# A change to a kernel

A Trainium2 kernel in raw Bass. Each change is traced through the code before it is run; then its result is given, and at the end why.

## The kernel

This version passes the check below. Parts that the changes do not touch are left out, as marked.

~~~python
from contextlib import ExitStack
import concourse.bass as bass
from concourse import mybir
P = 128
S_LEN, D = 2048, 256
HEADS, DH = 16, 16
CH = 64
KD = D // P
TILES = S_LEN // P
GROUPS = TILES // 2
NE, TOPK, FI = 16, 4, 176
FH = FI // 2
SH_I = 2 * FI
SH_K = -(-SH_I // P)
EPS = 1e-5
# ... lines 16 to 18 left out
VALID = 3 * HALF
MASKS = 2 * (CH - 1)
WIN = 3 * CH
CAP = S_LEN + P
STEPS = (S_LEN * TOPK + NE * (P - 1)) // P
ONE_V = 2 * DH
VC = ONE_V + 1
WIDE = 3
UNROLL, STEPS_RUN = 24, STEPS
# ... lines 28 to 34 stand in the diff
IDS = D + NE
HI_IN_TAIL, HI_AHEAD, LO_AHEAD = 11, 13, 5
LOW_STEPS = (0, 1, 3, 4, 5, 7, 8, 9, 11, 12, 13)
PLACES = TOPK * S_LEN
LD = 3 * 16
# ... lines 40 to 42 left out
I32 = mybir.dt.int32
# ... lines 44 to 47 left out
    eng.nop(nofuse=True)
# ... lines 49 to 55 left out
def runs(n, low, high=None):
    return not isinstance(n, int) or (n >= low and (high is None or n <= high))
class Chain:
    def __init__(self, eng, sem, base):
        self.eng, self.sem, self.base, self.k = eng, sem, base, 0
    def mark(self, ins):
        ins.then_inc(self.sem, 1)
        self.k += 1
        return self
    def wait(self, is_plain=False):
        self.eng.wait_ge(self.sem, self.base + self.k)
        if is_plain:
            plain(self.eng)
def three(eng, out, pairs):
    for i, (l_hi, l_lo, r_hi, r_lo) in enumerate(pairs):
        for j, (a, b) in enumerate(((l_hi, r_hi), (l_lo, r_hi), (l_hi, r_lo))):
            mm = eng.matmul(out, a, b, start=(i + j == 0), stop=(i == len(pairs) - 1 and j == 2))
    return mm
def inverse_std(eng, ch, mv, nw, rs, nm):
    v, y, a, b = [nw[:, i, :] for i in range(4)]
    ch.mark(eng.tensor_scalar(v, mv[:, :, 1], EPS, None, ALU.add)).wait()
    ch.mark(eng.tensor_scalar(y.bitcast(I32), v.bitcast(I32), -0.5, float(0x5F3759DF), ALU.mult, ALU.add)).wait()
    for i in range(3):
        ch.mark(eng.scalar_tensor_tensor(out=a, in0=y, scalar=-0.5, in1=y, op0=ALU.mult, op1=ALU.mult)).wait()
        ch.mark(eng.tensor_tensor(b, a, v, ALU.mult)).wait()
        to = rs[:, :] if i == 2 else y
        ch.mark(eng.scalar_tensor_tensor(out=to, in0=b, scalar=1.5, in1=y, op0=ALU.add, op1=ALU.mult)).wait()
    ch.mark(eng.scalar_tensor_tensor(out=nm[:, :], in0=mv[:, :, 0], scalar=-1.0, in1=rs[:, :], op0=ALU.mult, op1=ALU.mult))
# ... lines 84 to 107 left out
def values(eng, T, bank, g, win, halves):
    u, hT, w_hl = g % 2, T["hT"], T["w_hl"]
    for c in halves:
        mm = three(eng, bank[0:win.stop - win.start, c * D:(c + 1) * D],
# ... lines 112 to 127 left out
def load_raw(eng, A, T, low, high, loaded):
    at = slice(low, high)
    eng.dma_start(T["raw"][:, at, 0:W_GU], A["egu"][:, at].rearrange("p e k x -> p e (k x)")).then_inc(loaded, 16)
    eng.dma_start(T["raw"][0:FH, at, W_GU:W_EXP], A["ed"][:, at].rearrange("p e k x -> p e (k x)")).then_inc(loaded, 16)
def project_qkv(nc, A, T, ctx, own):
    def sb(name, shape, dt=F32):
        return ctx.enter_context(nc.sbuf_tensor(name, shape, dt))
    def pb(name, shape):
        return ctx.enter_context(nc.psum_tensor(name, shape, F32))
    def sem(name):
        return own.enter_context(nc.semaphore(name))
    def sems(name, n):
        return [sem(f"{name}{i}") for i in range(n)]
    ident, iota_e, mod, VW, K2, MM = [T[x] for x in ("ident", "iota_e", "mod", "VW", "K2", "MM")]
    mask_key, mask_qry, tri, r_hl, esc, wo_hl = [T[x] for x in ("mask_key", "mask_qry", "tri", "r_hl", "esc", "wo_hl")]
    q_scr, k_scr = T["q_scr"], T["k_scr"]
    lent_used = [0]
    def lent(*shape):
        at, size = lent_used[0], shape[0] * shape[1] * (shape[2] if len(shape) > 2 else 1)
        lent_used[0] = at + size
        flat = T["lent"][:, at:at + size]
        return flat.rearrange("p (a b) -> p a b", a=shape[0]) if len(shape) == 2 else \
            flat.rearrange("p (a b c) -> p a b c", a=shape[0], b=shape[1])
    c_in = sb("c_in", [P, KD])
    c_tmp = sb("c_tmp", [P, 4, KD])
    c_col = sb("c_col", [P, KD, P])
    wmod = lent(KD, 6 * D)
    ones_f = sb("ones_f", [P, P])
    gate_a = sb("gate_a", [P, D])
    g_tmp = sb("g_tmp", [P, 3, D])
    w_raw = lent(KD, 4 * D)
    w_hl, hT = T["w_hl"], T["hT"]
    r_raw = sb("r_raw", [P, KD, 2 * NE])
    mk_raw = sb("mk_raw", [MASKS + 1, WIN + P])
    tri_raw = sb("tri_raw", [P, 2, P])
    x_low = lent(2, 2, D)
# ... lines 164 to 178 stand in the diff
            ev.append(T["lent"][:, at:at + 4 * width].bitcast(F32R).rearrange("p (l m x) -> p l m x", l=2, m=2))
            at += 4 * width
    kc_ev = T["lent"][:, FIRST * W_EXP - 8 * CH:FIRST * W_EXP].bitcast(F32R).rearrange("p (l m x) -> p l m x", l=2, m=2)
    TH = [pb(f"TH{i}", [P, 512]) for i in range(2)]
    QB = [pb(f"QB{i}", [P, 512]) for i in range(4)]
    VB = [pb(f"VB{i}", [P, 512]) for i in range(2)]
# ... lines 185 to 207 stand in the diff
    @block.sync
    def _(eng):
        eng.dma_start(c_in[:, :], A["c"]).then_inc(c_ld, 16)
        def load_in(g):
            for c in range(2):
                first = c * (S_LEN // 2) + g * P
                eng.dma_start(x_in[g % 4][c * CH:(c + 1) * CH], A["x"][first:first + P, :].rearrange("(j q) d -> q j d", j=2)
                              ).then_inc(xin_ld[g % 4], 16)
        load_in(0)
        eng.dma_start(x_in[3][CH:P, 1, :], x_t[TILES - 1, 0]).then_inc(xin_ld[3], 16)
        eng.dma_start(ident[:, :], A["ident"]).then_inc(id_ld, 16)
        load_in(1)
        eng.wait_ge(xin_ld[1], 32)
# ... lines 221 to 223 left out
        eng.dma_start(w_raw[:, :, 3 * D:4 * D], A["wo"]).then_inc(wo_ld, 16)
# ... lines 225 to 228 left out
        eng.wait_ge(ln1_act, 2)
# ... lines 230 to 232 left out
        eng.dma_start(esc[:, 0, :], A["escale"].partition_broadcast(P)).then_inc(e_ld, 16)
        eng.dma_start(esc[:, 1, :], A["ebias"].partition_broadcast(P)).then_inc(e_ld, 16)
        eng.wait_ge(ln1_act, 4)
        load_in(4)
        eng.wait_ge(ln1_act, 6)
        load_in(5)
        def group(g, u, i):
            if g < GROUPS - 1:
# ... lines 241 to 245 left out
            if g < 2:
                eng.wait_ge(ln1_act, 2 * g + 8)
                load_in(g + 6)
            if g == GROUPS - 5:
                eng.wait_ge(qk_st[0], 32)
                load_queries(eng, T, 0, q0_ld)
            if g == GROUPS - 4:
                eng.wait_ge(kc_st, 16)
                for m in range(2):
                    load_keys(eng, T, 0, 0, m, k0_ld)
                    load_keys_ahead(eng, T, m, k0_ld)
            if g == GROUPS - 3:
                eng.wait_ge(qk_st[1], 32)
                for m in range(2):
                    load_keys(eng, T, 1, 1, m, k1_ld)
        for_groups(eng, group)
    @block.scalar
    def _(eng):
        eng.dma_start(wmod[:, :, 0:2 * D], A["wmod"][:, :, 0:2 * D]).then_inc(wm_ld[0], 16)
        eng.wait_ge(c_ld, 16)
        eng.activation(c_tmp[:, 0, :], c_in[:, :], ACT.Exp, scale=-1.0).then_inc(c_exp, 1)
        eng.wait_ge(xin_ld[0], 32)
        for j, w in enumerate(("wq", "wk", "wv")):
            eng.dma_start(w_raw[:, :, j * D:(j + 1) * D], A[w]).then_inc(w_ld, 16)
# ... lines 270 to 304 stand in the diff
                if g == 0 and j >= 2:
                    eng.activation(kc_ev[:, 0, j % 2, :].rearrange("p (c x) -> p c x", c=2), of_window(QB[j])[:, :, 0:CH],
                                   ACT.Copy)
                    eng.activation(ev[:, 0, j % 2, :].rearrange("p (c x) -> p c x", c=2), of_window(QB[j])[:, :, CH:WIN],
# ... lines 309 to 316 stand in the diff
                    eng.activation(m_raw[:, 2 * b:2 * b + 2, :].rearrange("p a d -> p (a d)"), VB[b][:, :], ACT.Copy).then_inc(vb_cp, 1)
            if runs(g, 0, GROUPS - 3):
                normalise_x(g + 2)
            if g == GROUPS - 3:
                eng.wait_ge(k_ld, 64)
                eng.wait_ge(valid_set, 5)
                eng.wait_ge(q0_ld, LD)
            if GROUPS - 3 <= g < GROUPS - 1:
                c = g - (GROUPS - 3)
                eng.activation(T["Q2"][0][:, :, c, :], T["QC"][:, :, 1, :], ACT.Copy,
                               scale=T["half"][0:VALID + 1, c:c + 1]).then_inc(T["q_spread"], 1)
            if g == GROUPS - 2:
                eng.wait_ge(k0_ld, 4 * LD)
                eng.activation(K2[2][0:VALID, :, CH:P], K2[0][0:VALID, :, CH:P], ACT.Copy).then_inc(cst, 1)
            if g < GROUPS - 1:
                keep_values(eng, T, VB[u][:, :], g)
            if g == 0:
                eng.wait_ge(v0_mm, 1)
                eng.activation(VW[0:CH, 0:HEADS, 0:2 * DH].rearrange("p h (w d) -> p w h d", w=2),
                               VB[1][0:CH, :].rearrange("p (w h d) -> p w h d", w=2, h=HEADS), ACT.Copy).then_inc(v0_ev, 1)
            if g in (1, GROUPS - 1):
                eng.wait_ge(k_ld, 64)
                eng.activation(MM[g // 2 % 2][0:MASKS, :].rearrange("p (h x) -> p h x", h=HEADS),
                               mk_raw[0:MASKS, WIN:].unsqueeze(1).broadcast_to([MASKS, HEADS, P]), ACT.Copy).then_inc(mm_set, 1)
            if g == 3:
                eng.activation(mask_key[:, :], mk_raw[:, 0:WIN], ACT.Copy).then_inc(cst, 1)
                eng.activation(mask_qry[:, :], mk_raw[0:MASKS, WIN:], ACT.Copy).then_inc(cst, 1)
                eng.activation(tri[:, :, :], tri_raw[:, :, :], ACT.Copy).then_inc(cst, 1)
            if g == 4:
# ... lines 346 to 352 stand in the diff
    def _(eng):
        eng.memset(x_in[3][0:CH, 1, :], 0.0).then_inc(no_row, 1)
        eng.memset(K2[2][VALID:VALID + 1, :, CH:P].bitcast(F32), 0.0).then_inc(valid_set, 1)
        eng.memset(K2[2][VALID:VALID + 1, :, 0:CH].bitcast(F32), -BIG).then_inc(valid_set, 1)
        eng.memset(T["QC"][VALID:VALID + 1, :, :, :].bitcast(F32), 1.0).then_inc(valid_set, 1)
        for par in range(2):
            eng.memset(K2[par][VALID:VALID + 1, :, :].bitcast(F32), 0.0).then_inc(valid_set, 1)
        eng.wait_ge(valid_set, 5)
# ... lines 361 to 389 stand in the diff
    @block.vector
    def _(eng):
        def f(ap):
            return ap.bitcast(F32)
        eng.memset(ones_f[:, :], 1.0).then_inc(c_dve, 1)
        ch = Chain(eng, c_dve, 1)
        eng.wait_ge(c_exp, 1)
        ch.mark(eng.tensor_scalar(c_tmp[:, 1, :], c_tmp[:, 0, :], 1.0, None, ALU.add)).wait()
        ch.mark(eng.reciprocal(c_tmp[:, 2, :], c_tmp[:, 1, :])).wait()
# ... lines 399 to 480 stand in the diff
                eng.wait_ge(r_hi, 1)
# ... lines 482 to 487 stand in the diff
                    eng.tensor_tensor(kc[1].rearrange("p (c x) -> p c x", c=2), of_window(QB[j])[:, :, 0:CH],
                                      f(kc[0].rearrange("p (c x) -> p c x", c=2)), ALU.subtract)
                    eng.tensor_tensor(lo.rearrange("p (c x) -> p c x", c=2), of_window(QB[j])[:, :, CH:WIN],
# ... lines 491 to 500 stand in the diff
                eng.tensor_tensor(wo_hl[:, :, 1, :], w_raw[:, :, 3 * D:4 * D], f(wo_hl[:, :, 0, :]), ALU.subtract).then_inc(wo_lo, 1)
        for_groups(eng, group)
    @block.tensor
    def _(eng):
        def modulation(b, bank):
            for k in range(KD):
# ... lines 507 to 536 stand in the diff
                    eng.wait_ge(qk_lo, 4 * g + j - 3)
                cols = slice((j // 2) * D + (j % 2) * P, (j // 2) * D + (j % 2) * P + P)
                if j < 2 or g:
                    dst = QB[j][:, 0:2 * P].rearrange("p (c x) -> p c x", c=2)
                    src = [[hT[:, u, k, hl, :, CH:WIN] for hl in range(2)] for k in range(KD)]
                else:
# ... lines 543 to 551 stand in the diff
            if g == 0:
                eng.wait_ge(vb_cp, 2)
                eng.wait_ge(w_lo, 3)
            elif g == 1:
                eng.wait_ge(v0_ev, 1)
            elif g < GROUPS - 1:
                eng.wait_ge(v_ev, 2 * g - 2)
            if g < GROUPS - 1:
                values(eng, T, VB[u], g, slice(CH, WIN), (0, 1)).then_inc(v_mm, 1)
            if g == 0:
                values(eng, T, VB[1], g, slice(0, CH), (0, 1)).then_inc(v0_mm, 1)
        for_groups(eng, group)
def attention_and_routing(nc, A, T, ctx, own):
    def sb(name, shape, dt=F32):
        return ctx.enter_context(nc.sbuf_tensor(name, shape, dt))
    def pb(name, shape):
        return ctx.enter_context(nc.psum_tensor(name, shape, F32))
    def sem(name):
        return own.enter_context(nc.semaphore(name))
    def sems(name, n):
        return [sem(f"{name}{i}") for i in range(n)]
    ident, iota_e, mod, VW, QC, K2, MM = [T[x] for x in ("ident", "iota_e", "mod", "VW", "QC", "K2", "MM")]
    mask_key, mask_qry, tri, r_hl, esc, wo_hl = [T[x] for x in ("mask_key", "mask_qry", "tri", "r_hl", "esc", "wo_hl")]
# ... lines 575 to 578 left out
    ln_st = sb("ln2_st", [P, 2, 6])
    ln_mv = sb("ln2_mv", [P, 2, 2])
    ln_nw = sb("ln2_nw", [P, 4, 2])
    ln_rs = sb("ln2_rs", [P, 2])
    ln_nm = sb("ln2_nm", [P, 2])
# ... lines 584 to 589 left out
    xn2 = sb("xn2", [P, 2, D])
    h2t = sb("h2t", [P, 2, D])
# ... lines 592 to 608 left out
    h2, slot_u, disp = T["h2"], T["slot_u"], T["disp"]
    count, steps_c, pad_i, step_i = T["count"], T["steps_c"], T["pad_i"], T["step_i"]
    X, Y = pb("X", [P, 512]), pb("Y", [P, 512])
    SB = [pb(f"SB{i}", [P, 512]) for i in range(2)]
    TB = [pb(f"TB{i}", [P, 512]) for i in range(2)]
    O = pb("O", [P, 2, 512])
# ... lines 615 to 620 left out
    ln2_dve, ln2_act, ln2_mod, h2_ready = [sem(x) for x in ("ln2_dve", "ln2_act", "ln2_mod", "h2_ready")]
# ... lines 622 to 629 left out
    def q2_of(n, t):
        return T["Q2_early"] if n == 1 else Q2[t]
    def slots(p):
        return slice(4, 6) if p == PAIRS - 1 else slice(2 * (p % 2), 2 * (p % 2) + 2)
    def modulate(eng, p, sent):
# ... lines 635 to 647 stand in the diff
        k_of = [onehot[:, par, :, k, :] for k in range(TOPK)]
        eng.wait_ge(r_pool, RP_OPS * g + RP_OPS)
        eng.wait_ge(r_dve, R_OPS * g + R_OPS)
        c.mark(eng.tensor_tensor(rw[:, 0], rt[:, 7, :, :], esc[:, 0:1, :].broadcast_to([P, 2, NE]), ALU.mult)).wait(True)
        c.mark(eng.tensor_scalar(rw[:, 1], rw[:, 0], 1.0, None, ALU.add)).wait()
        c.mark(eng.tensor_tensor(h2[:, slots(g), D:IDS], mask_e[:, par].bitcast(F32), rw[:, 1], ALU.mult))
        c.mark(eng.tensor_tensor(pl[:, 0], k_of[1], k_of[3], ALU.add))
        c.mark(eng.tensor_tensor(pl[:, 1], k_of[2], k_of[3], ALU.add)).wait(True)
        c.mark(eng.tensor_tensor(pl[:, 2], pl[:, 0], T["ids"][:, bass.ds(n, 2)].unsqueeze(2).broadcast_to([P, 2, NE]), ALU.add)).wait()
        c.mark(eng.tensor_tensor(pl[:, 0], pl[:, 2], pl[:, 1], ALU.add)).wait(True)
        c.mark(eng.tensor_tensor(pl[:, 2], pl[:, 0], pl[:, 1], ALU.add)).wait(True)
        c.mark(eng.tensor_copy(h2[:, slots(g), IDS:HW].bitcast(U32), pl[:, 2]))
        assert c.k == RP_OPS
# ... lines 661 to 739 left out
    def _(eng):
# ... lines 741 to 748 left out
        def normalise_x1(p, u):
            eng.wait_ge(ln2_dve, L2_OPS * (p + 1))
            if runs(p, 1):
                eng.wait_ge(ln2_mod, p)
            for a in range(2):
                eng.activation(xn2[:, a, :], x1[:, 2 * u + a, :], ACT.Identity, bias=ln_nm[:, a:a + 1],
                               scale=ln_rs[:, a:a + 1]).then_inc(ln2_act, 1)
        def h2_hi(p):
            eng.wait_ge(th2_mm, p + 1)
            eng.activation(h2T[:, 0], X[:, :].rearrange("p (a k x) -> p a k x", a=2, k=KD), ACT.Copy).then_inc(h2T_hi, 1)
        def router_exp(g, part):
            if part == 0:
                eng.wait_ge(r_mm, g + 1)
                v = X[:, 0:4 * NE].rearrange("p (a u x) -> p a u x", a=2, u=2)
                eng.activation(rt[:, 0, :, :], v[:, :, 0, :], ACT.Exp, scale=-1.0).then_inc(r_act, 1)
# ... lines 764 to 766 left out
        def spread(n, t, c, count):
# ... lines 768 to 771 left out
            eng.activation(q2_of(n, t)[:, :, c, :], QC[:, :, 1 - t % 2, :], ACT.Copy, scale=half[0:VALID + 1, c:c + 1]).then_inc(q_spread, 1)
        def exps(n, q):
# ... lines 774 to 776 left out
            eng.activation(prob[:, q, :], TB[q % 2][:, :], ACT.Exp, scale=SCALE).then_inc(exp_done, 1)
        def keys_on(g, m):
            if g == 1:
                eng.wait_ge(T["k1_ld"], 2 * LD)
            else:
                eng.wait_ge(keys_ld[m], LD * (g - 1))
            hs = slice(m * HEADS // 2, (m + 1) * HEADS // 2)
# ... lines 784 to 790 stand in the diff
        eng.wait_ge(mt_cp, 1)
        eng.dma_start(MM[0][MASKS:MASKS + 1, :].bitcast(F32).rearrange("o (h x) -> o h x", h=HEADS),
                      mT[:, 0, :].bitcast(F32)).then_inc(mm_ld[0], 16)
        keep_values(eng, T, O[:, 1, :], GROUPS - 1)
# ... lines 795 to 850 left out
        eng.nop(nofuse=True).then_inc(r_pool, RP_OPS)
# ... lines 852 to 892 left out
    def _(eng):
        def f(ap):
            return ap.bitcast(F32)
# ... lines 896 to 923 left out
        def moments(m, tm, p):
            a = tm % 2
            ch = Chain(eng, ln2_dve, L2_OPS * p + 2 * a)
            if runs(p, 1) or a:
                ch.wait()
            eng.wait_ge(res_done, m + 1)
            plain(eng)
            ch.mark(eng.bn_stats(ln_st[:, a, :], x1[:, tm, :])).wait(True)
            ch.mark(eng.bn_aggr(ln_mv[:, a, :], ln_st[:, a, :]))
        def deviations(p):
            ch = Chain(eng, ln2_dve, L2_OPS * p + 4)
            if runs(p, 1):
                eng.wait_ge(ln2_act, 2 * p)
            ch.wait()
            inverse_std(eng, ch, ln_mv, ln_nw, ln_rs, ln_nm)
            assert ch.k == L2_OPS - 4
# ... lines 940 to 1096 left out
    def _(eng):
# ... lines 1098 to 1103 left out
        def scores(n, t, q):
# ... lines 1105 to 1107 left out
            bank = SB[q % 2]
            eng.matmul(bank[:, :].rearrange("p (h x) -> p h x", h=4), mask_qry[:, :],
                       mask_key[0:MASKS, place(j)].unsqueeze(1).broadcast_to([MASKS, 4, P]), start=True, stop=True)
            for hh in range(4):
                mm = eng.matmul(bank[:, hh * P:(hh + 1) * P], queries(n, t, 4 * q + hh), keys(par, 4 * q + hh, j),
                                start=False, stop=True, skip_group_check=True)
            mm.then_inc(s_mm, 1)
        def scores_t(n, t, q):
# ... lines 1116 to 1118 left out
            bank = TB[q % 2]
            eng.matmul(bank[:, :], mask_key[:, place(j)], MM[p2][:, 4 * P * q:4 * P * (q + 1)], start=True, stop=True)
            for hh in range(4):
                mm = eng.matmul(bank[:, hh * P:(hh + 1) * P], keys(par, 4 * q + hh, j), queries(n, t, 4 * q + hh),
                                start=False, stop=True, skip_group_check=True)
            mm.then_inc(st_mm, 1)
        def weigh(n, q):
            eng.wait_ge(exp_done, 4 * n + q + 1)
            for hh in range(4):
                head = 4 * q + hh
                at = (head % 8) * VC
                mm = eng.matmul(O[:, head // 8, at:at + WIDE * VC], prob[:, q, hh * P:(hh + 1) * P],
# ... lines 1131 to 1135 left out
        def transpose_o(m):
            eng.wait_ge(nrm, 3 * m + 3)
            for k in range(KD):
                mm = eng.transpose(Y[:, k * P:(k + 1) * P], o_n[:, k * P:(k + 1) * P], ident[:, :])
# ... lines 1140 to 1144 left out
        def transpose_h2(p):
            eng.wait_ge(h2_ready, p + 1)
            for a in range(2):
                for k in range(KD):
                    o = (2 * a + k) * P
                    mm = eng.transpose(X[:, o:o + P], h2[:, slots(p).start + a, k * P:(k + 1) * P], ident[:, :])
            mm.then_inc(th2_mm, 1)
        def router(g):
            eng.wait_ge(h2T_lo, g + 1)
            for a in range(2):
                mm = three(eng, X[:, a * 2 * NE:(a + 1) * 2 * NE],
                           [(h2T[:, 0, a, k, :], h2T[:, 1, a, k, :], r_hl[:, k, 0, :], r_hl[:, k, 1, :]) for k in range(KD)])
            mm.then_inc(r_mm, 1)
        def ranks(g, par, bank):
            eng.wait_ge(r_dve, R_OPS * g + R_OPS)
            for a in range(2):
                eng.matmul(bank[:, a * NE:(a + 1) * NE], tri[:, 0, :], mask_e[:, par, a, :], start=True, stop=False)
                mm = eng.matmul(bank[:, a * NE:(a + 1) * NE], tri[:, 1, :], msum[:, par, a, :], start=False, stop=True)
            mm.then_inc(rank_mm, 1)
        eng.nop(nofuse=True).then_inc(rank_mm, 1)
# ... lines 1165 to 1251 left out
        for a in range(2):
            mm = eng.matmul(TB[1][0:1, a * P:(a + 1) * P], entry_c[:, a:a + 1], ident[:, :], start=True, stop=True)
        mm.then_inc(col_mm, 1)
def experts_and_output(nc, A, T, out, ctx, own):
    def sb(name, shape, dt=F32):
        return ctx.enter_context(nc.sbuf_tensor(name, shape, dt))
    def pb(name, shape):
        return ctx.enter_context(nc.psum_tensor(name, shape, F32))
    def sem(name):
        return own.enter_context(nc.semaphore(name))
    def sems(name, n):
        return [sem(f"{name}{i}") for i in range(n)]
    ident, step_i, gb, raw, lo, h2 = [T[x] for x in ("ident", "step_i", "gb", "raw", "lo", "h2")]
# ... lines 1265 to 1282 left out
    XT = [pb(f"XT{i}", [P, 512]) for i in range(2)]
    GU = [pb(f"GU{i}", [P, 512]) for i in range(2)]
    HT = [pb(f"HT{i}", [P, 512]) for i in range(2)]
# ... lines 1286 to 1306 left out
    def dn_of(tensor, e, k):
        at = W_GU if tensor is lo else 0
# ... lines 1309 to 1315 left out
    def load_add(eng, q):
        at = slice(4 * q, 4 * q + 4)
        eng.dma_start(to_add[:, at, :], T["x1_scr"].rearrange("(p n) d -> p n d", p=P)[:, at, :]).then_inc(add_ld[q], 16)
    def load_planes(eng, g):
        at = slice(2 * g, 2 * g + 2)
        eng.dma_start(planes[:, at], ys[0:PLACES, :].rearrange("(p n k) d -> p n k d", p=P, k=TOPK)[:, at]).then_inc(four_ld[g], 16)
    @block.sync
    def _(eng):
# ... lines 1324 to 1348 left out
        def store_out(g):
            at = slice(2 * g, 2 * g + 2)
# ... lines 1351 to 1360 left out
    def _(eng):
# ... lines 1362 to 1366 left out
        def gate(w, p2, bank, width):
            eng.wait_ge(gu_mm, w + 1)
            if runs(w, 2):
                eng.wait_ge(gated, w - 1)
            eng.activation(g_act[:, p2, 0:width], bank[:, 0:width], ACT.Silu).then_inc(silu, 1)
# ... lines 1372 to 1464 left out
    def _(eng):
# ... lines 1466 to 1494 left out
        def add_kept(g, part):
            at = slice(2 * g, 2 * g + 2)
# ... lines 1497 to 1562 left out
    def _(eng):
        def transpose_x(w, t, count):
            eng.wait_ge(xs_ld[t], 16 * count)
            for k in range(KD):
                mm = eng.transpose(XT[t % 2][:, k * P:(k + 1) * P], x_st[:, t, k * P:(k + 1) * P], ident[:, :])
# ... lines 1568 to 1570 left out
        def transpose_a(w, p2, rows, blocks):
            eng.wait_ge(gated, w + 1)
            for k in range(blocks):
                mm = eng.transpose(HT[p2][0:rows, k * P:(k + 1) * P], h_act[:, p2, k * rows:(k + 1) * rows], ident[:, :])
            mm.then_inc(ht_mm, 1)
        def shared_gate_up(w, p2):
# ... lines 1577 to 1580 left out
            for u in range(2):
                mm = three(eng, GU[u][:, 0:SH_I], [x_pairs(p2, k) + (sgu_hi[:, k, u, :], sgu_lo[:, k, u, :]) for k in range(KD)])
# ... lines 1583 to 1639 left out
def program(nc, A, out):
    with ExitStack() as keep:
        T = {}
        for name, shape in (("q_scr", (GROUPS, 2, 2, 2, P, P)), ("k_scr", (GROUPS, 2, 2, 2, P, P)), ("kc_scr", (2, 2, 2, P, CH)),
                            ("x1_scr", (S_LEN, D)), ("h2_scr", (S_LEN, D)), ("xs_scr", (NE * CAP + 4 * P, HW)),
                            ("ys_scr", (PLACES + (NE + 4) * P, D))):
            T[name] = nc.dram_tensor(name, shape, F32).ap()
        for name, shape, dt in (("ident", [P, P], F32), ("iota_e", [P, 2, NE], F32), ("gb", [P, D], F32), ("count", [P, NE], F32),
# ... lines 1648 to 1650 left out
            T[name] = keep.enter_context(nc.sbuf_tensor(name, shape, dt))
        T["disp"] = [keep.enter_context(nc.semaphore(f"disp{t}")) for t in range(4)]
        for name in ("w_first", "w_rest", "pad_st", "w_hi2", "q_spread"):
            T[name] = keep.enter_context(nc.semaphore(name))
        T["sent"] = [keep.enter_context(nc.semaphore(f"sent{p}")) for p in range(2)]
        with ExitStack() as last_use:
            T["to_add"] = last_use.enter_context(nc.sbuf_tensor("to_add", [P, TILES, D], F32))
        for name, shape in (("gu_hi", [P, NE, W_GU]), ("dn_hi", [P, NE, W_DN])):
            T[name] = keep.enter_context(nc.sbuf_tensor(name, shape, F32R))
# ... lines 1660 to 1663 left out
        at = KD * 6 * D
        T["hT"] = gu_place[:, at:at + 8 * KD * WIN].rearrange("p (b k l c x) -> p b k l c x", b=2, k=KD, l=2, c=2)
        at = 4 * q_size
        T["MM"] = [gu_place[0:MASKS + 1, at:at + HEADS * P]]
        at = at + HEADS * P
        T["wo_hl"] = gu_place[:, at:at + KD * 2 * D].rearrange("p (k l x) -> p k l x", k=KD, l=2)
# ... lines 1670 to 1672 left out
        with ExitStack() as early:
            early.enter_context(nc.sbuf_tensor("below_early", [P, KD * 10 * D], F32))
            T["Q2_early"] = early.enter_context(nc.sbuf_tensor("Q2_early", [rows, HEADS, 2, CH], F32R))
        raw = place.enter_context(nc.sbuf_tensor("raw", [P, NE, W_EXP], F32))
        flat = raw[:, :, :].rearrange("p e x -> p (e x)")
        at_v, at_x1 = FIRST * W_EXP, FIRST * W_EXP + (TILES * HEADS + WIDE - 1) * VC
        T["raw"], T["lent"] = raw, flat[:, 0:at_v]
        T["VW"] = flat[:, at_v:at_x1].rearrange("p (h x) -> p h x", x=VC)
        at_raw = at_v + (TILES - 2) * HEADS * VC
# ... lines 1682 to 1688 stand in the diff
                T[name] = shared.enter_context(nc.sbuf_tensor(name, shape, dt))
            T["MM"].append(shared.enter_context(nc.sbuf_tensor("MM_1", [MASKS + 1, HEADS * P], F32R)))
            T["block"] = shared.enter_context(nc.Block())
            with ExitStack() as ctx:
                project_qkv(nc, A, T, ctx, keep)
# ... lines 1694 to 1698 left out
        T["lo"] = keep.enter_context(nc.sbuf_tensor("lo", [P, NE, W_EXP], F32R))
        with ExitStack() as ctx:
            experts_and_output(nc, A, T, out, ctx, keep)
def constants():
# ... lines 1703 to 1716 left out
    iotas = np.broadcast_to(np.stack([e, e * CAP]), (P, 2, NE))
# ... lines 1718 to 1758 left out
~~~

## The check

Each version is built for the chip and then run in the instruction-level simulator with its race detector on. The run must end, and the outputs must be finite and agree with the reference within bounds. A version can fail by a data race, a semaphore race, a deadlock, NaN or inf, wrong values, a read of memory that it has not written, or a refusal by the build. The simulator fills memory that was never written with NaN and refuses most reads of bytes that still belong to an earlier tile.

## Change 1, to the kernel above

~~~diff
--- before.py
+++ after.py
@@ -28,7 +28,7 @@
 FIRST = NE // 2
 W_GU, W_DN = KD * 2 * FI, 2 * D
 TB_PAD, TB_COL = 2, 20
-L1_FRONT, L1_PAIR, L1_OPS, L2_OPS = 18, 16, 20, 16
+L1_FRONT, INV_OPS, L2_OPS = 18, 17, 16
 R_OPS, P_OPS, RP_OPS = 20, 4, 9
 W_EXP = W_GU + W_DN
 HW = D + 2 * NE
@@ -164,15 +164,15 @@
     x_high = T["x1"].rearrange("p (b j) d -> p b j d", b=2)
     x_in = [x_low[:, 0], x_low[:, 1], x_high[:, 0], x_high[:, 1]]
     ln_st = sb("ln_st", [P, 5, 6])
-    ln_mv = sb("ln_mv", [P, 5, 2])
+    ln_mv = sb("ln_mv", [P, 5, 4, 2])
     ln_nw = sb("ln_nw", [P, 4, 5])
     ln_rs = sb("ln_rs", [P, 3, 5])
     ln_nm = sb("ln_nm", [P, 3, 5])
-    xn_f = sb("xn_f", [P, 3, D])
+    xn_f = sb("xn_f", [P, D])
+    hT_f = sb("hT_f", [P, KD, WIN * 2])
+    m_col = sb("m_col", [P, 2, KD])
     m_raw = T["m_raw"]
-    xn = lent(2, D)
-    h_t = lent(2, D)
-    h = sb("h", [P, 2, D])
+    xn = [lent(2, D), sb("xn_odd", [P, 2, D])]
     q_ev, k_ev = [], []
     for at in (FIRST * W_EXP - 4 * (4 * P + 2 * CH), 0):
         for ev, width in ((q_ev, 2 * P), (k_ev, 2 * P)):
@@ -185,23 +185,26 @@
     c_ld, wm_ld, w_ld, k_ld, e_ld = sem("c_ld"), sems("wm_ld", 2), sem("w_ld"), sem("k_ld"), sem("e_ld")
     id_ld, wo_ld, vb_cp, r_hi, no_row = sem("id_ld"), sem("wo_ld"), sem("vb_cp"), sem("r_hi"), sem("no_row")
     c_exp, c_dve, c_col_done = sem("c_exp"), sem("c_dve"), sem("c_col_done")
-    mod_mm, mod_cp, gate_dve = sem("mod_mm"), sem("mod_cp"), sem("gate_dve")
-    w_hi, w_lo, wo_dve, wo_hi, wo_lo, cst = [sem(x) for x in ("w_hi", "w_lo", "wo_dve", "wo_hi", "wo_lo", "cst")]
+    mod_mm, mod_cp, gate_pool = sem("mod_mm"), sem("mod_cp"), sem("gate_pool")
+    w_hi, w_lo, wo_pool, wo_hi, wo_lo, cst = [sem(x) for x in ("w_hi", "w_lo", "wo_pool", "wo_hi", "wo_lo", "cst")]
     valid_set, z_st = sem("valid_set"), sem("z_st")
     xin_ld = sems("xin_ld", 4)
-    ln1_dve, ln1_act, ln1_mod, h1_ready = [sem(x) for x in ("ln1_dve", "ln1_act", "ln1_mod", "h1_ready")]
-    f_mod = sem("f_mod")
+    ln1_dve, ln1_bn, ln1_pool, ln1_act = [sem(x) for x in ("ln1_dve", "ln1_bn", "ln1_pool", "ln1_act")]
+    hT_mod = sem("hT_mod")
     th1_mm, hT_hi, hT_lo, mm_set = sem("th1_mm"), sem("hT_hi"), sem("hT_lo"), sem("mm_set")
     kc_st = sem("kc_st")
     qk_mm, qk_hi, qk_lo, qk_st = sem("qk_mm"), sem("qk_hi"), sem("qk_lo"), sems("qk_st", 2)
     q0_ld, k0_ld, k1_ld = sem("q0_ld"), sem("k0_ld"), sem("k1_ld")
     v_mm, v_ev, v0_mm, v0_ev, v_cp = sem("v_mm"), sem("v_ev"), sem("v0_mm"), sem("v0_ev"), sem("v_cp")
     T.update(valid_set=valid_set, k_ld=k_ld, e_ld=e_ld, z_st=z_st, cst=cst, mod_cp=mod_cp, wo_lo=wo_lo, qk_lo=qk_lo, qk_st=qk_st,
-             q0_ld=q0_ld, k0_ld=k0_ld, k1_ld=k1_ld, v_mm=v_mm, v_ev=v_ev, v_cp=v_cp, mm_set=mm_set, q_ev=q_ev, k_ev=k_ev, h1_ready=h1_ready)
+             q0_ld=q0_ld, k0_ld=k0_ld, k1_ld=k1_ld, v_mm=v_mm, v_ev=v_ev, v_cp=v_cp, mm_set=mm_set, q_ev=q_ev, k_ev=k_ev, th1_mm=th1_mm)
     block = T["block"]
     x_t = A["x"].rearrange("(c n q) d -> n c q d", c=2, n=TILES)
     def of_window(bank):
         return bank[:, 0:2 * WIN].rearrange("p (c x) -> p c x", c=2)
+    def transposed(g, k):
+        tiles = 3 if g == 0 else 2
+        return TH[k][:, 0:tiles * P].rearrange("p (j c q) -> p c j q", j=tiles, c=2)
     def for_groups(eng, body):
         for g in range(GROUPS):
             body(g, g % 2, g // 2)
@@ -270,35 +273,39 @@
         eng.dma_start(wmod[:, :, 2 * D:6 * D], A["wmod"][:, :, 2 * D:6 * D]).then_inc(wm_ld[1], 16)
         def normalise_x(g):
             at, to = (0, 1) if g == 0 else (1, 0) if g == 1 else (1 + g // 2 % 2, 2 * (g % 2))
-            eng.wait_ge(ln1_dve, L1_FRONT + (L1_PAIR if g else 0) + L1_OPS * (g // 2))
             if g:
-                eng.wait_ge(ln1_mod, g)
+                eng.wait_ge(ln1_pool, INV_OPS * (g // 2 + 1))
+            if g >= 2:
+                eng.wait_ge(th1_mm, g - 1)
             for j in range(2):
-                eng.activation(xn[:, j, :], x_in[g % 4][:, j, :], ACT.Identity, bias=ln_nm[:, at, to + j:to + j + 1],
+                eng.activation(xn[g % 2][:, j, :], x_in[g % 4][:, j, :], ACT.Identity, bias=ln_nm[:, at, to + j:to + j + 1],
                                scale=ln_rs[:, at, to + j:to + j + 1]).then_inc(ln1_act, 1)
         def w_high(j):
             eng.wait_ge(w_ld, 48)
             eng.activation(w_hl[:, :, 0, j * D:(j + 1) * D], w_raw[:, :, j * D:(j + 1) * D], ACT.Copy).then_inc(w_hi, 1)
-        def h_hi(g, par, tiles):
-            eng.wait_ge(th1_mm, g + 2)
+        def h_hi(g, par):
+            eng.wait_ge(th1_mm, g + 1)
             if runs(g, 2):
                 eng.wait_ge(v_mm, g - 1)
-            v = TH[par][:, :].rearrange("p (j k c q) -> p j k c q", j=2, k=KD, c=2)
-            for j in tiles:
-                eng.activation(hT[:, par, :, 0, :, CH * (2 - j):CH * (3 - j)], v[:, j], ACT.Copy).then_inc(hT_hi, 1)
+            for k in range(KD):
+                if k:
+                    eng.wait_ge(hT_mod, 2 * g + 1)
+                eng.activation(hT[:, par, k, 0, :, 0 if g == 0 else CH:WIN].rearrange("p c (j q) -> p c j q", q=CH),
+                               transposed(g, k), ACT.Identity, bias=m_col[:, 0, k:k + 1],
+                               scale=m_col[:, 1, k:k + 1]).then_inc(hT_hi, 1)
         eng.wait_ge(ln1_dve, L1_FRONT)
-        eng.activation(xn_f[:, 0, :], x_in[3][:, 1, :], ACT.Identity, bias=ln_nm[:, 0, 0:1],
+        eng.activation(xn_f[:, :], x_in[3][:, 1, :], ACT.Identity, bias=ln_nm[:, 0, 0:1],
                        scale=ln_rs[:, 0, 0:1]).then_inc(ln1_act, 2)
         normalise_x(0)
+        eng.wait_ge(mod_cp, 2)
+        h_hi(0, 0)
         for j in range(3):
             w_high(j)
-        h_hi(0, 0, (0, 1))
-        eng.wait_ge(th1_mm, 1)
-        eng.activation(hT[:, 0, :, 0, :, 0:CH], TH[1][:, D:2 * D].rearrange("p (k c q) -> p k c q", k=KD, c=2),
-                       ACT.Copy).then_inc(hT_hi, 1)
         normalise_x(1)
         def group(g, u, i):
             for j, ev in enumerate((q_ev[u], q_ev[u], k_ev[u], k_ev[u])):
+                if j == 3 and runs(g, 0, GROUPS - 2):
+                    h_hi(g + 1, 1 - u)
                 if j == 0 and g >= 2:
                     eng.wait_ge(qk_st[u], 32 * i)
                 eng.wait_ge(qk_mm, 4 * g + j + 1)
@@ -309,8 +316,6 @@
                                    ACT.Copy).then_inc(qk_hi, 1)
                 else:
                     eng.activation(ev[:, 0, j % 2, :], QB[j][:, 0:2 * P], ACT.Copy).then_inc(qk_hi, 1)
-            if runs(g, 0, GROUPS - 2):
-                h_hi(g + 1, 1 - u, (0, 1))
             if g == 0:
                 for b in range(2):
                     eng.wait_ge(mod_mm, 2 + b)
@@ -346,7 +351,7 @@
                 eng.wait_ge(e_ld, 64)
                 eng.activation(r_hl[:, :, 0, :], r_raw[:, :, :], ACT.Copy).then_inc(r_hi, 1)
             if isinstance(g, int) and g == GROUPS - 3:
-                eng.wait_ge(wo_dve, KD)
+                eng.wait_ge(wo_pool, KD)
                 eng.activation(wo_hl[:, :, 0, :], w_raw[:, :, 3 * D:4 * D], ACT.Copy).then_inc(wo_hi, 1)
         for_groups(eng, group)
     @block.gpsimd
@@ -361,29 +366,60 @@
         eng.memset(VW[:, 0:(TILES - 2) * HEADS, ONE_V:VC], 1.0).then_inc(cst, 1)
         eng.wait_ge(cst, 1)
         eng.wait_ge(no_row, 1)
-        def modulate(g):
-            eng.wait_ge(ln1_act, 2 * g + 4)
-            if g:
-                eng.wait_ge(h1_ready, g)
-            eng.tensor_tensor(h_t[:, :, :], xn[:, :, :], mod[:, 1:2, :].broadcast_to([P, 2, D]), ALU.mult).then_inc(ln1_mod, 1)
-            eng.wait_ge(ln1_mod, g + 1)
-            if g:
-                eng.wait_ge(th1_mm, g + 1)
-            eng.tensor_tensor(h[:, :, :], h_t[:, :, :], mod[:, 0:1, :].broadcast_to([P, 2, D]), ALU.add).then_inc(h1_ready, 1)
+        def deviations(i):
+            ch = Chain(eng, ln1_pool, INV_OPS * i)
+            at, n, of = ((1, 2, 1), (2, 4, 2), (1, 4, 3), (2, 4, 4))[i]
+            eng.wait_ge(ln1_dve, L1_FRONT)
+            eng.wait_ge(ln1_bn, (4, 12, 20, 28)[i])
+            if i:
+                ch.wait()
+            if i >= 2:
+                eng.wait_ge(ln1_act, {2: 6, 3: 10}[i])
+            v, y, a, b = [ln_nw[:, q, 0:n] for q in range(4)]
+            rs, nm, mean = ln_rs[:, at, 0:n], ln_nm[:, at, 0:n], ln_mv[:, of, 0:n, 0]
+            ch.mark(eng.tensor_scalar(v, ln_mv[:, of, 0:n, 1], EPS, None, ALU.add))
+            ch.mark(eng.tensor_scalar(nm, mean, -1.0, None, ALU.mult)).wait()
+            ch.mark(eng.tensor_scalar(y.bitcast(I32), v.bitcast(I32), -0.5, float(0x5F3759DF), ALU.mult, ALU.add))
+            ch.mark(eng.tensor_scalar(v, v, -0.5, None, ALU.mult)).wait()
+            for r in range(3):
+                ch.mark(eng.tensor_tensor(a, y, y, ALU.mult)).wait()
+                ch.mark(eng.tensor_tensor(b, a, v, ALU.mult)).wait()
+                ch.mark(eng.tensor_scalar(a, b, 1.5, None, ALU.add)).wait()
+                ch.mark(eng.tensor_tensor(rs if r == 2 else y, a, y, ALU.mult)).wait()
+            ch.mark(eng.tensor_tensor(nm, nm, rs, ALU.mult))
+            assert ch.k == INV_OPS
+        def gate(i):
+            raw = m_raw[:, 3 * i, :]
+            ch = Chain(eng, gate_pool, 5 * i)
+            if i:
+                ch.wait()
+            eng.wait_ge(vb_cp, 2)
+            sign, size = g_tmp[:, 1, :], g_tmp[:, 0, :]
+            ch.mark(eng.tensor_scalar(size, raw, 0.0, 2.0, ALU.is_ge, ALU.mult)).wait()
+            ch.mark(eng.tensor_scalar(sign, size, -1.0, None, ALU.add)).wait()
+            ch.mark(eng.tensor_tensor(g_tmp[:, 2, :], sign, raw, ALU.mult)).wait()
+            ch.mark(eng.tensor_scalar(size, g_tmp[:, 2, :], 0.25, None, ALU.max)).wait()
+            eng.tensor_tensor((gate_a[:, :], T["gb"][:, :])[i], sign, size, ALU.mult).then_inc(gate_pool, 1)
         def values_on(g):
             eng.wait_ge(v_ev, 2 * g + 1)
             if g == GROUPS - 2:
-                eng.wait_ge(gate_dve, 10)
+                eng.wait_ge(gate_pool, 10)
                 eng.wait_ge(mod_cp, 4)
             at = HEADS * (2 * g + 1)
             eng.tensor_scalar(VW[0:CH, at + HEADS:at + 2 * HEADS, 0:2 * DH], VW[0:CH, at:at + HEADS, 0:2 * DH], 1.0, None,
                               ALU.mult).then_inc(v_cp, 1)
-        eng.wait_ge(mod_cp, 2)
-        modulate(0)
-        modulate(1)
+        deviations(0)
+        deviations(1)
         def group(g, u, i):
-            if runs(g, 0, GROUPS - 3):
-                modulate(g + 2)
+            if g in (0, 2):
+                deviations(2 + g // 2)
+            if g in (1, 4):
+                gate(g // 4)
+            if g == 3:
+                eng.wait_ge(wo_ld, 16)
+                eng.wait_ge(gate_pool, 5)
+                for k in range(KD):
+                    eng.tensor_tensor(w_raw[:, k, 3 * D:4 * D], w_raw[:, k, 3 * D:4 * D], gate_a[:, :], ALU.mult).then_inc(wo_pool, 1)
             if runs(g, 0, GROUPS - 2):
                 values_on(g)
         for_groups(eng, group)
@@ -399,82 +435,65 @@
         ch.mark(eng.tensor_tensor(c_tmp[:, 3, :], c_in[:, :], c_tmp[:, 2, :], ALU.mult)).wait()
         for k in range(KD):
             eng.tensor_scalar(c_col[:, k, :], ones_f[:, :], c_tmp[:, 3, k:k + 1], None, ALU.mult).then_inc(c_col_done, 1)
-        def stats(tiles, at, base):
-            n = len(tiles)
-            ch = Chain(eng, ln1_dve, base)
-            if base:
-                ch.wait()
+        def moments(tiles, of, ch):
             plain(eng)
             for j, x in enumerate(tiles):
                 ch.mark(eng.bn_stats(ln_st[:, j, :], x))
             ch.wait(True)
-            for j in range(n):
-                ch.mark(eng.bn_aggr(ln_mv[:, j, :], ln_st[:, j, :]))
-            ch.wait()
-            inverse_std(eng, ch, ln_mv[:, 0:n], ln_nw[:, :, 0:n], ln_rs[:, at, 0:n], ln_nm[:, at, 0:n])
-            assert ch.k == {2: L1_PAIR, 3: L1_FRONT, 4: L1_OPS}[n]
-        def stats_of_two(g):
+            for j in range(len(tiles)):
+                ch.mark(eng.bn_aggr(ln_mv[:, of, j, :], ln_st[:, j, :]))
+        def moments_of_two(g):
             for b in range(2):
                 eng.wait_ge(xin_ld[(g + b) % 4], 32 * (g // 4 + 1) + (16 if (g + b) % 4 == 3 else 0))
-            if g >= 4:
-                eng.wait_ge(ln1_act, {4: 6, 6: 10}[g])
-            stats([x_in[(g + b) % 4][:, j, :] for b in range(2) for j in range(2)], 1 + g // 2 % 2, L1_FRONT + L1_PAIR + L1_OPS * (g // 2 - 1))
+            ch = Chain(eng, ln1_bn, 4 + 8 * (g // 2 - 1))
+            ch.wait()
+            moments([x_in[(g + b) % 4][:, j, :] for b in range(2) for j in range(2)], 1 + g // 2, ch)
         def w_low(j):
             eng.wait_ge(w_hi, j + 1)
             eng.tensor_tensor(w_hl[:, :, 1, j * D:(j + 1) * D], w_raw[:, :, j * D:(j + 1) * D],
                               f(w_hl[:, :, 0, j * D:(j + 1) * D]), ALU.subtract).then_inc(w_lo, 1)
-        def h_lo(g, par, tiles):
-            v = TH[par][:, :].rearrange("p (j k c q) -> p j k c q", j=2, k=KD, c=2)
-            eng.wait_ge(hT_hi, 2 * g + 3 if g else 2)
-            for j in tiles:
-                eng.tensor_tensor(hT[:, par, :, 1, :, CH * (2 - j):CH * (3 - j)], v[:, j],
-                                  f(hT[:, par, :, 0, :, CH * (2 - j):CH * (3 - j)]), ALU.subtract).then_inc(hT_lo, 1)
+        def h_lo(g, par):
+            eng.wait_ge(th1_mm, g + 1)
+            if runs(g, 1):
+                eng.wait_ge(hT_lo, 2 * g)
+            wide = (3 if g == 0 else 2) * P
+            for k in (1, 0):
+                if k == 0:
+                    eng.wait_ge(hT_hi, 2 * g + 1)
+                eng.tensor_scalar(hT_f[:, k, 0:wide].rearrange("p (c j q) -> p c j q", c=2, q=CH), transposed(g, k),
+                                  m_col[:, 1, k:k + 1], m_col[:, 0, k:k + 1], ALU.mult, ALU.add).then_inc(hT_mod, 1)
+            eng.wait_ge(hT_mod, 2 * g + 2)
+            for k in range(KD):
+                dst = slice(0 if g == 0 else CH, WIN)
+                if k:
+                    eng.wait_ge(hT_hi, 2 * g + 2)
+                eng.tensor_tensor(hT[:, par, k, 1, :, dst], hT_f[:, k, 0:wide].rearrange("p (c x) -> p c x", c=2),
+                                  f(hT[:, par, k, 0, :, dst]), ALU.subtract).then_inc(hT_lo, 1)
         eng.wait_ge(no_row, 1)
         eng.wait_ge(xin_ld[0], 32)
         eng.wait_ge(xin_ld[3], 16)
-        stats([x_in[3][:, 1, :]] + [x_in[0][:, j, :] for j in range(2)], 0, 0)
+        ch = Chain(eng, ln1_dve, 0)
+        moments([x_in[3][:, 1, :]] + [x_in[0][:, j, :] for j in range(2)], 0, ch)
+        ch.wait()
+        inverse_std(eng, ch, ln_mv[:, 0, 0:3], ln_nw[:, :, 0:3], ln_rs[:, 0, 0:3], ln_nm[:, 0, 0:3])
+        assert ch.k == L1_FRONT
         eng.wait_ge(mod_mm, 1)
-        eng.tensor_scalar(mod[:, 1, :], QB[0][:, D:2 * D], 1.0, None, ALU.add).then_inc(mod_cp, 1)
-        eng.tensor_scalar(mod[:, 0, :], QB[0][:, 0:D], 1.0, None, ALU.mult).then_inc(mod_cp, 1)
+        eng.tensor_scalar(m_col[:, 1, :], QB[0][:, KD:2 * KD], 1.0, None, ALU.add).then_inc(mod_cp, 1)
+        eng.tensor_scalar(m_col[:, 0, :], QB[0][:, 0:KD], 1.0, None, ALU.mult).then_inc(mod_cp, 1)
+        eng.wait_ge(xin_ld[1], 32)
+        eng.wait_ge(ln1_dve, L1_FRONT)
+        moments([x_in[1][:, j, :] for j in range(2)], 1, Chain(eng, ln1_bn, 0))
         eng.wait_ge(mod_cp, 2)
-        eng.wait_ge(ln1_act, 2)
-        eng.tensor_tensor(xn_f[:, 1, :], xn_f[:, 0, :], mod[:, 1, :], ALU.mult).then_inc(f_mod, 1)
-        eng.wait_ge(f_mod, 1)
-        eng.tensor_tensor(xn_f[:, 2, :], xn_f[:, 1, :], mod[:, 0, :], ALU.add).then_inc(f_mod, 1)
-        eng.wait_ge(xin_ld[1], 32)
-        stats([x_in[1][:, j, :] for j in range(2)], 1, L1_FRONT)
-        w_low(0)
-        h_lo(0, 0, (0, 1))
-        eng.wait_ge(hT_hi, 3)
-        eng.tensor_tensor(hT[:, 0, :, 1, :, 0:CH], TH[1][:, D:2 * D].rearrange("p (k c q) -> p k c q", k=KD, c=2),
-                          f(hT[:, 0, :, 0, :, 0:CH]), ALU.subtract).then_inc(hT_lo, 1)
-        w_low(1)
-        w_low(2)
-        def gate(i):
-            raw = m_raw[:, 3 * i, :]
-            ch = Chain(eng, gate_dve, 5 * i)
-            if i:
-                ch.wait()
-            eng.wait_ge(vb_cp, 2)
-            ch.mark(eng.tensor_scalar(g_tmp[:, 2, :], raw, -1.0, 0.25, ALU.mult, ALU.max))
-            ch.mark(eng.tensor_scalar(g_tmp[:, 1, :], raw, 0.0, 2.0, ALU.is_ge, ALU.mult)).wait()
-            ch.mark(eng.tensor_tensor(g_tmp[:, 0, :], raw, g_tmp[:, 2, :], ALU.max)).wait()
-            eng.scalar_tensor_tensor(out=(gate_a[:, :], T["gb"][:, :])[i], in0=g_tmp[:, 1, :], scalar=-1.0,
-                                     in1=g_tmp[:, 0, :], op0=ALU.add, op1=ALU.mult).then_inc(gate_dve, 2)
+        h_lo(0, 0)
+        for j in range(3):
+            w_low(j)
+        moments_of_two(2)
         def constants(g):
-            if g == 2:
-                gate(0)
-            elif g == 4:
-                eng.wait_ge(wo_ld, 16)
-                eng.wait_ge(gate_dve, 5)
-                for k in range(KD):
-                    eng.tensor_tensor(w_raw[:, k, 3 * D:4 * D], w_raw[:, k, 3 * D:4 * D], gate_a[:, :], ALU.mult).then_inc(wo_dve, 1)
-            elif g == 5:
-                eng.tensor_scalar(mod[:, 2, :], m_raw[:, 1, :], 1.0, None, ALU.mult).then_inc(mod_cp, 1)
-                eng.tensor_scalar(mod[:, 3, :], m_raw[:, 2, :], 1.0, None, ALU.add).then_inc(mod_cp, 1)
-                gate(1)
+            if g == 4:
+                eng.tensor_scalar(mod[:, 0, :], m_raw[:, 1, :], 1.0, None, ALU.mult).then_inc(mod_cp, 1)
+                eng.tensor_scalar(mod[:, 1, :], m_raw[:, 2, :], 1.0, None, ALU.add).then_inc(mod_cp, 1)
             elif g == 6:
-                eng.wait_ge(gate_dve, 10)
+                eng.wait_ge(gate_pool, 10)
                 eng.wait_ge(mod_cp, 4)
                 eng.memset(VW[:, (TILES - 2) * HEADS:TILES * HEADS, ONE_V:VC], 1.0).then_inc(cst, 1)
                 eng.memset(VW[:, TILES * HEADS:, :], 0.0).then_inc(cst, 1)
@@ -482,6 +501,8 @@
                 eng.tensor_tensor(r_hl[:, :, 1, :], r_raw[:, :, :], f(r_hl[:, :, 0, :]), ALU.subtract).then_inc(cst, 1)
         def group(g, u, i):
             for j, ev in enumerate((q_ev[u], q_ev[u], k_ev[u], k_ev[u])):
+                if j == 3 and runs(g, 0, GROUPS - 2):
+                    h_lo(g + 1, 1 - u)
                 eng.wait_ge(qk_hi, 4 * g + j + 1)
                 if g == 0 and j >= 2:
                     hi, lo, kc = ev[:, 0, j % 2, :], ev[:, 1, j % 2, :], [kc_ev[:, l, j % 2, :] for l in range(2)]
@@ -491,10 +512,8 @@
                                       f(hi.rearrange("p (c x) -> p c x", c=2)), ALU.subtract).then_inc(qk_lo, 1)
                 else:
                     eng.tensor_tensor(ev[:, 1, j % 2, :], QB[j][:, 0:2 * P], f(ev[:, 0, j % 2, :]), ALU.subtract).then_inc(qk_lo, 1)
-            if runs(g, 0, GROUPS - 2):
-                h_lo(g + 1, 1 - u, (0, 1))
-            if g in (0, 1, 3):
-                stats_of_two((2, 4, None, 6)[g])
+            if g in (0, 2):
+                moments_of_two(4 + g)
             constants(g)
             if isinstance(g, int) and g == GROUPS - 2:
                 eng.wait_ge(wo_hi, 1)
@@ -507,30 +526,35 @@
                 mm = eng.matmul(bank[:, :], c_col[:, k, :], wmod[:, k, 2 * D * b:2 * D * (b + 1)], start=(k == 0),
                                 stop=(k == KD - 1))
             mm.then_inc(mod_mm, 1)
-        def transpose_h(g, par, tiles):
-            eng.wait_ge(h1_ready, g + 1)
+        def columns():
+            for i in range(2 * KD):
+                for k in range(KD):
+                    mm = eng.matmul(QB[0][:, i:i + 1], wmod[:, k, i * P:(i + 1) * P], c_tmp[:, 3, k:k + 1], start=(k == 0),
+                                    stop=(k == KD - 1))
+            mm.then_inc(mod_mm, 1)
+        def transpose_h(g, par):
+            eng.wait_ge(ln1_act, 2 * g + 4)
             if runs(g, 1):
-                eng.wait_ge(hT_lo, 2 * g + 1 if g == 1 else 2 * g - 1)
-            for j in tiles:
+                eng.wait_ge(hT_lo, 2 * g)
+            for j in (1, 0):
                 for k in range(KD):
-                    o = (2 * j + k) * P
-                    mm = eng.transpose(TH[par][:, o:o + P], h[:, j, k * P:(k + 1) * P], ident[:, :])
+                    at = ((2 if g == 0 else 1) - j) * P
+                    mm = eng.transpose(TH[k][:, at:at + P], xn[g % 2][:, j, k * P:(k + 1) * P], ident[:, :])
             mm.then_inc(th1_mm, 1)
-        eng.wait_ge(c_col_done, 2)
+        eng.wait_ge(c_dve, 4)
         eng.wait_ge(wm_ld[0], 16)
-        modulation(0, QB[0])
+        columns()
         eng.wait_ge(id_ld, 16)
-        eng.wait_ge(f_mod, 2)
+        eng.wait_ge(ln1_act, 2)
         for k in range(KD):
-            mm = eng.transpose(TH[1][:, D + k * P:D + (k + 1) * P], xn_f[:, 2, k * P:(k + 1) * P], ident[:, :])
-        mm.then_inc(th1_mm, 1)
-        transpose_h(0, 0, (0, 1))
+            eng.transpose(TH[k][:, 0:P], xn_f[:, k * P:(k + 1) * P], ident[:, :])
+        transpose_h(0, 0)
         eng.wait_ge(mod_cp, 2)
         def group(g, u, i):
-            eng.wait_ge(hT_lo, 2 * g + 3 if g else 2)
+            eng.wait_ge(hT_lo, 2 * g + 2)
             for j in range(4):
-                if g == 0 and j == 2:
-                    eng.wait_ge(hT_lo, 3)
+                if j == 3 and runs(g, 0, GROUPS - 2):
+                    transpose_h(g + 1, 1 - u)
                 if g == 0 and j % 2 == 0:
                     eng.wait_ge(w_lo, j // 2 + 1)
                 if runs(g, 1):
@@ -543,9 +567,8 @@
                     dst = of_window(QB[j])
                     src = [[hT[:, u, k, hl, :, :] for hl in range(2)] for k in range(KD)]
                 three(eng, dst, [(w_hl[:, k, 0, cols], w_hl[:, k, 1, cols], *src[k]) for k in range(KD)]).then_inc(qk_mm, 1)
-            if runs(g, 0, GROUPS - 2):
-                transpose_h(g + 1, 1 - u, (0, 1))
             if g == 0:
+                eng.wait_ge(c_col_done, 2)
                 eng.wait_ge(wm_ld[1], 16)
                 modulation(1, VB[0])
                 modulation(2, VB[1])
@@ -635,13 +658,13 @@
         eng.wait_ge(ln2_act, 2 * p + 2)
         if runs(p, 1):
             eng.wait_ge(h2_ready, p)
-        eng.tensor_tensor(h2t[:, :, :], xn2[:, :, :], mod[:, 3:4, :].broadcast_to([P, 2, D]), ALU.mult).then_inc(ln2_mod, 1)
+        eng.tensor_tensor(h2t[:, :, :], xn2[:, :, :], mod[:, 1:2, :].broadcast_to([P, 2, D]), ALU.mult).then_inc(ln2_mod, 1)
         eng.wait_ge(ln2_mod, p + 1)
         if sent is not None:
             eng.wait_ge(h2_st[p % 2], 32 * sent + 32)
             for j in range(2):
                 eng.wait_ge(disp[2 * (p % 2) + j], 16 * TOPK * sent + 16)
-        eng.tensor_tensor(h2[:, slots(p), 0:D], h2t[:, :, :], mod[:, 2:3, :].broadcast_to([P, 2, D]), ALU.add).then_inc(h2_ready, 1)
+        eng.tensor_tensor(h2[:, slots(p), 0:D], h2t[:, :, :], mod[:, 0:1, :].broadcast_to([P, 2, D]), ALU.add).then_inc(h2_ready, 1)
     def weights(eng, g, n):
         par = g % 2
         c = Chain(eng, r_pool, RP_OPS * g + RP_OPS)
@@ -784,7 +807,7 @@
             for at, of in ((0, (g - 1) % 2), (1, g % 2)):
                 ins = eng.activation(K2[2][0:VALID, hs, CH * at:CH * (at + 1)], K2[of][0:VALID, hs, CH * at:CH * (at + 1)], ACT.Copy)
             ins.then_inc(k_even, 1)
-        eng.wait_ge(T["h1_ready"], GROUPS)
+        eng.wait_ge(T["th1_mm"], GROUPS)
         for c in range(2):
             spread(1, 1, c, None)
         max_out(0, 0, 0)
@@ -1682,7 +1705,7 @@
         T["m_raw"] = flat[:, at_raw:at_raw + 4 * D].rearrange("p (a d) -> p a d", a=4)
         T["x1"] = flat[:, at_x1:at_x1 + 4 * D].rearrange("p (t d) -> p t d", t=4)
         with ExitStack() as shared:
-            for name, shape, dt in (("mod", [P, 4, D], F32), ("esc", [P, 2, NE], F32),
+            for name, shape, dt in (("mod", [P, 2, D], F32), ("esc", [P, 2, NE], F32),
                                     ("mask_key", [MASKS + 1, WIN], F32R), ("mask_qry", [MASKS, P], F32R),
                                     ("tri", [P, 2, P], F32R), ("r_hl", [P, KD, 2, 2 * NE], F32R),
                                     ("half", [P, 2], F32)):
~~~

### Trace

1. The hunks in order.
- Constants: L1_PAIR and L1_OPS go; INV_OPS = 17.
- Buffers: ln_mv becomes [P,5,4,2]; xn_f shrinks; hT_f, m_col and xn_odd are added; h and h_t go.
- Semaphores: gate_pool, wo_pool, ln1_bn, ln1_pool and hT_mod replace older ones; T exports th1_mm.
- ACT: normalise_x has two xn buffers; h_hi applies scale and bias from m_col per k, and moves before j == 3.
- Pool: deviations, gate and the wo scaling replace modulate.
- DVE: moments replace stats; h_lo writes hT_f; mod keeps two rows.
- PE: columns() replaces modulation(0); transposes go to TH[k].
- Attention: mod indices and the th1_mm wait.
- Shared: mod is [P,2,D].

2. Counts. Front: 3 bn_stats + 3 bn_aggr + inverse_std (2 + 9 + 1) = 18 = L1_FRONT. ln1_bn: the pair gives 4, and each moments_of_two gives 8 from bases 4, 12, 20, so 12, 20, 28 match `(4, 12, 20, 28)[i]`. Deviations: 4 + 12 + 1 = 17. normalise_x waits 17, 34, 34, 51, 51, 68, 68 for g = 1..7, and its (at, to) pairs match the deviations table. A gate gives 4 + 1 = 5, two give 10. All agree.

3. Does columns() yield the right vector? Column i sums wmod[:, k, iP:(i+1)P] against c_tmp[:, 3, k] with out [128,1]. i = 0,1 is shift and i = 2,3 is scale; m_col takes 0:2 and 2:4 plus 1. Each column starts and ends before the next start flag, which by the Trainium skill's PSUM page clears bits, not data. c_dve reaches 1 + 3 = 4 once c_tmp[:, 3] is written. QB[0] is rewritten only after PE waits mod_cp 2. mod_mm then runs 1, 2, 3, matching `mod_mm, 2 + b`.

4. Layout. g = 0: xn_f at 0:P, j = 1 at P, j = 0 at 2P; `transposed` yields [P,2,3,64] into hT x 0:192, so j = 1 lands at CH and j = 0 at 2CH, as before. For g ≥ 1, j = 1 is at 0 and j = 0 at P, into CH:WIN. hT_f has 384 columns; widths 384 and 256 fit.

5. Can ACT and DVE meet in one TH bank? ACT takes TH[0] while DVE takes TH[1]. DVE reads TH[0] after `hT_hi, 2 * g + 1`; ACT reads TH[1] after `hT_mod, 2 * g + 1`. Each waits on the other's first operation only, so there is neither collision nor cycle. PE rewrites TH for g after hT_lo 2g, which follows both readers. g = 1 waits 2, g = 7 waits 14. DVE rewrites hT_f only after that same count.

6. xn reuse. normalise_x(2) waits th1_mm 1, after transpose_h(0); normalise_x(7) waits 6. transpose_h(g) waits ln1_act 2g + 4: 4, 10 at g = 3, 18 at g = 7.

7. Is there a cycle? PE at j == 3 of group g needs normalise_x(g+1), issued at the end of ACT group g-1, or before group 0. ACT h_hi(g+1) needs that transpose and v_mm g, from the previous group. DVE g = 2 needs load_in(7) at ln1_act 10, from ACT group 1; deviations(3) follows and feeds ACT group 4. No cycle appears in the printed lines; sync lines 221 to 232 are partly left out.

8. Buffers in deviations: ln_rs slot 1 is rewritten after ln1_act 6 (normalise 1 done), slot 2 after 10 (normalise 3 done). ln_nw is shared with DVE, whose use ends at L1_FRONT, and Pool waits that. Inside, y reads v, and the next Pool operation writes `v` in place with no wait between them. Could v be overwritten before y reads it? Both touch the same partitions, and the Trainium skill's GPSIMD page says a core starts N+1 after finishing its share of N, so each core has read v before it scales it. The read-after-write steps all wait: `b = a*v` comes after a count covering both. Whether the race detector charges this write-after-read is not shown; it stays the weakest spot. The arithmetic is y(1.5 - 0.5·v·y²), as before.

9. The removed DVE gate carried `vb_cp, 2`. DVE now reads m_raw at g = 4 without it. By then it has waited for qk_hi 20, from ACT instructions later than the m_raw copies; the Trainium skill calls ACT's queue strict FIFO, and kc_ev's unmarked copy already relies on the following increment. Pool's gate waits vb_cp itself. The VW tail memset waits gate_pool 10 and mod_cp 4, covering every m_raw reader. Gate values: sign times max(|raw|, 0.25), equal to the old form. Gate reads SBUF only, so Pool touches no PSUM.

10. wo: Pool g = 3 multiplies after gate_pool 5 and wo_ld; ACT waits wo_pool 2 at g = 5; DVE follows wo_hi. No PE or DVE use of those columns falls between.

11. Attention's wait. Q2_early starts at 5120 floats and spans 2048, over x_low (5120 to 6144), even xn (to 6656) and the former h_t. th1_mm 8 means transpose_h(7) is done, after the x_low readers and xn[0]'s last transpose. h_t no longer exists. mod rows: 3 becomes 1 (scale + 1), 2 becomes 0 (shift), consistent with the writes at g = 4.

12. Space: -512 (xn_f) - 512 (h) + 512 (xn_odd) + 768 (hT_f) + 34 - 512 (mod) floats is below zero.

13. Weighing: the counts, banks, layout and handshakes close. The riskiest new access is the in-place `v` scaling behind y's read, closed by the per-core order on Pool though not by a wait; if it is charged, it would be a data race. Next is m_raw without vb_cp, closed by `eng.wait_ge(qk_hi, 4 * g + j + 1)`. The forecast is a pass.

Verdict before the run: it passes the check (chance of passing: 66 in 100).

### Result

The version passed the check. It also gave the right result on a Trainium2 chip.

## Why change 1 passed

A near version failed with a data race:

~~~text
PsumBankConflict: PSUM bank conflict (core 0): Activation READ(TH0) and the earlier DVE READ(TH0) both use PSUM bank 0, partitions 0-31, and nothing orders them: the earlier instruction is DVE instruction #31 and engine Activation is only synchronized with DVE instructions through #26.
[cut]
~~~

From that version to this one:

~~~diff
--- before.py
+++ after.py
@@ -203,8 +203,7 @@
     def of_window(bank):
         return bank[:, 0:2 * WIN].rearrange("p (c x) -> p c x", c=2)
-    def transposed(bank):
-        return bank[:, :].rearrange("p (k j c q) -> p k c j q", k=KD, j=2, c=2)
-    def tiles_of(g, ap):
-        return ap.rearrange("p c (j q) -> p c j q", j=3 if g == 0 else 2)
+    def transposed(g, k):
+        tiles = 3 if g == 0 else 2
+        return TH[k][:, 0:tiles * P].rearrange("p (j c q) -> p c j q", j=tiles, c=2)
     def for_groups(eng, body):
         for g in range(GROUPS):
@@ -290,7 +289,8 @@
                 eng.wait_ge(v_mm, g - 1)
             for k in range(KD):
-                src = TH[k][:, 0:2 * WIN].rearrange("p (j c q) -> p c j q", j=3, c=2) if g == 0 else transposed(TH[par])[:, k]
-                dst = hT[:, par, k, 0, :, 0 if g == 0 else CH:WIN]
-                eng.activation(tiles_of(g, dst), src, ACT.Identity, bias=m_col[:, 0, k:k + 1],
+                if k:
+                    eng.wait_ge(hT_mod, 2 * g + 1)
+                eng.activation(hT[:, par, k, 0, :, 0 if g == 0 else CH:WIN].rearrange("p c (j q) -> p c j q", q=CH),
+                               transposed(g, k), ACT.Identity, bias=m_col[:, 0, k:k + 1],
                                scale=m_col[:, 1, k:k + 1]).then_inc(hT_hi, 1)
         eng.wait_ge(ln1_dve, L1_FRONT)
@@ -458,12 +458,14 @@
                 eng.wait_ge(hT_lo, 2 * g)
             wide = (3 if g == 0 else 2) * P
-            for k in range(KD):
-                src = TH[k][:, 0:2 * WIN].rearrange("p (j c q) -> p c j q", j=3, c=2) if g == 0 else transposed(TH[par])[:, k]
-                eng.tensor_scalar(hT_f[:, k, 0:wide].rearrange("p (c j q) -> p c j q", c=2, q=CH), src, m_col[:, 1, k:k + 1],
-                                  m_col[:, 0, k:k + 1], ALU.mult, ALU.add).then_inc(hT_mod, 1)
+            for k in (1, 0):
+                if k == 0:
+                    eng.wait_ge(hT_hi, 2 * g + 1)
+                eng.tensor_scalar(hT_f[:, k, 0:wide].rearrange("p (c j q) -> p c j q", c=2, q=CH), transposed(g, k),
+                                  m_col[:, 1, k:k + 1], m_col[:, 0, k:k + 1], ALU.mult, ALU.add).then_inc(hT_mod, 1)
+            eng.wait_ge(hT_mod, 2 * g + 2)
             for k in range(KD):
                 dst = slice(0 if g == 0 else CH, WIN)
-                eng.wait_ge(hT_hi, 2 * g + k + 1)
-                eng.wait_ge(hT_mod, 2 * g + k + 1)
+                if k:
+                    eng.wait_ge(hT_hi, 2 * g + 2)
                 eng.tensor_tensor(hT[:, par, k, 1, :, dst], hT_f[:, k, 0:wide].rearrange("p (c x) -> p c x", c=2),
                                   f(hT[:, par, k, 0, :, dst]), ALU.subtract).then_inc(hT_lo, 1)
@@ -534,9 +536,9 @@
             eng.wait_ge(ln1_act, 2 * g + 4)
             if runs(g, 1):
-                eng.wait_ge(hT_lo, 2 if g == 1 else 2 * g - 2)
+                eng.wait_ge(hT_lo, 2 * g)
             for j in (1, 0):
                 for k in range(KD):
-                    dst = TH[k][:, (2 - j) * P:(3 - j) * P] if g == 0 else TH[par][:, (2 * k + 1 - j) * P:(2 * k + 2 - j) * P]
-                    mm = eng.transpose(dst, xn[g % 2][:, j, k * P:(k + 1) * P], ident[:, :])
+                    at = ((2 if g == 0 else 1) - j) * P
+                    mm = eng.transpose(TH[k][:, at:at + P], xn[g % 2][:, j, k * P:(k + 1) * P], ident[:, :])
             mm.then_inc(th1_mm, 1)
         eng.wait_ge(c_dve, 4)
~~~

The riskiest place is ACT and DVE both reading the transposed tile from PSUM: ACT for `hT`'s high part, DVE for `hT_f`. Every group puts k = 0 in TH[0] and k = 1 in TH[1]. ACT goes 0 then 1, DVE 1 then 0, and they swap on `eng.wait_ge(hT_mod, 2 * g + 1)` and `eng.wait_ge(hT_hi, 2 * g + 1)`. Each wait needs only the other's first read, so there is no cycle. PE refills both banks after `hT_lo` 2g, behind both readers.

The near version had ACT and DVE take k in the same order with neither wait before its PSUM read. In group 0 both read TH[0]; later groups kept both k in `TH[par]`. The message names two reads of TH0. Counting compute instructions from 1, DVE #26 is the second `mod_cp` write, which ACT waits for. Four moments instructions follow, so #31 is likely `h_lo(0)`'s first `tensor_scalar`.

The deciding rule is in the message and in the Trainium skill's PSUM page: two engines on one bank and quadrant collide, reads against reads included. That page measured wrong data and status 1004 on trn2; no chip run of the near version is shown.

The trace in hindsight. The forecast was right. Step 5 decided it, with the opposite k order and the two handshakes. Recounted: `deviations` 4 + 12 + 1 = 17, front 18, `ln1_bn` 4, 12, 20, 28, `ln1_act` 18 at g = 7, space change -222 floats. Steps 7 and 12 rest partly on left-out lines. Step 8 left open whether the in-place scaling of `v` behind `y`'s read is charged: the simulator's pass shows it is not, and the chip run gave the right result. Step 9's `m_raw` read without its own `vb_cp` wait also went uncharged.

To carry over. When ACT and DVE are both made to read one matmul or transpose result, list for each group the PSUM bank each touches in order, and find the semaphore between any two visits to one bank, even when both only read.
